# A change to a kernel

A Trainium2 kernel in raw Bass. Each change is traced through the code before it is run; then its result is given, and at the end why.

## The inputs

From the reference program:

~~~python
kernel_name = 'mk_gnn_preln_d2_gnn_r16_192b42'
~~~

The reference program's inputs, by name, type and shape:

~~~text
x: float32 [3125, 256]
src: int32 [100000]
dst: int32 [100000]
edge_attr_64: float32 [100000, 64]
edge_type_16: int32 [100000]
L0_gnn_W1: float32 [320, 256]
L0_gnn_b1: float32 [256]
L0_gnn_W2: float32 [256, 256]
L0_gnn_b2: float32 [256]
L0_gnn_Wg: float32 [320, 256]
L0_gnn_bg: float32 [256]
L0_gnn_gamma: float32 [256]
L0_gnn_beta: float32 [256]
L1_gnn_Wf: float32 [16, 256, 256]
L1_gnn_Wb: float32 [16, 256, 256]
L1_gnn_loop_weight: float32 [256, 256]
L1_gnn_forward_bias: float32 [256]
L1_gnn_backward_bias: float32 [256]
L1_gnn_self_bias: float32 [256]
~~~

## The kernel

This version passes the check below. Parts that the changes do not touch are left out, as marked.

~~~python
import concourse.bass as bass
from concourse import mybir
from contextlib import ExitStack
F32 = mybir.dt.float32
F32R = mybir.dt.float32r
I32 = mybir.dt.int32
ALU = mybir.AluOpType
ACT = mybir.ActivationFunctionType
AX = mybir.AxisListType
RMAX = bass.bass_isa.ReduceOp.max
P = 128
NODES, H, DE, RELS = 3125, 256, 64, 16
EDGES = 100000
NB = -(-NODES // P)
NPAD = NB * P
LAST = NODES - (NB - 1) * P
J = 4
SE = J * P
ST = -(-EDGES // SE)
COLS = ST * J
HK = H // P
AW = H + 2
NQ = RELS
EPS = 1e-5
NW = 15
OB = 6
SI = COLS // 8
S1 = 12
T1 = 2 * SI + NQ // 2 + 1
S2 = SI // 4 + 1
T2 = T1 + 2 * SI + 4
RG = 4
RI = P // RG
RR = COLS // RG
RP = ST // RG
GS = 4
QS = 24
# ... lines 38 to 40 left out
def gnn_program(nc, x, dst_l, src_l, typ_l, ea_t, W1, b1, W2, b2, Wg, bg, gamma, beta,
                Wrel, Wl, fbias, bbias, sbias, out):
    ptab = nc.dram_tensor("ptab", (NPAD, 2 * H), F32, kind="Internal").ap()
    proj = [nc.dram_tensor(f"proj{d}", (RELS * NPAD, H), F32, kind="Internal").ap() for d in range(2)]
    sorted1 = nc.dram_tensor("sorted1", (P, COLS), F32, kind="Internal").ap()
    sorted2 = nc.dram_tensor("sorted2", (P, COLS), F32, kind="Internal").ap()
    ctx = ExitStack()
    with ctx:
        def sb(name, shape, dt=F32):
            return ctx.enter_context(nc.sbuf_tensor(name, shape, dt))
        def pb(name, shape):
            return ctx.enter_context(nc.psum_tensor(name, shape, F32))
        def sem(name):
            return ctx.enter_context(nc.semaphore(name))
        res = sb("res", [P, NB, H])
        acc = sb("acc", [P, NB, AW])
        stats = sb("stats", [P, NB, 6])
        mv = sb("mv", [P, NB, 2])
        rstd = sb("rstd", [P, NB])
        nmr = sb("nmr", [P, NB])
        inv = sb("inv", [P, NB])
        eps_t = sb("eps_t", [P, 1])
        ones_c = sb("ones_c", [P, 1])
        ws = sb("ws", [P, 2, 2, 2 * H], F32R)
        w2s = ws[:, 0, :, :].rearrange("p c (k f) -> p c k f", k=HK)
        wbs = ws[:, 1, :, :]
        bias_k = sb("bias_k", [P, 2, H], F32R)
        ones_k = sb("ones_k", [P, P], F32R)
        fbias_b = sb("fbias_b", [P, H])
        some = sb("some", [P, NB])
        brow = sb("brow", [1, 2 * H])
        ones_row = sb("ones_row", [1, P])
        gamma_b = sb("gamma_b", [P, H])
        beta_b = sb("beta_b", [P, H])
        sbias_b = sb("sbias_b", [P, H])
        ident = sb("ident", [P, P])
        iota = sb("iota", [P, P])
        base = sb("base", [P, NB])
        dst_f = sb("dst_f", [P, COLS])
        src_f = sb("src_f", [P, COLS])
        row_src = sb("row_src", [P, COLS], I32)
        src_t = sb("src_t", [P, COLS], I32)
        key = sb("key", [P, COLS])
        srt = sb("srt", [P, COLS])
        row_dst = sb("row_dst", [P, COLS], I32)
# ... lines 86 to 90 left out
        fa = sb("fa", [P, 10240])
        pbuf = fa[:, 0:4096].rearrange("p (a j f) -> p a j f", a=2, j=J)
        gate = fa[:, 4096:6144].rearrange("p (a j f) -> p a j f", a=2, j=J)
        ea = fa[:, 8192:9216].rearrange("p (a e) -> p a e", a=2)
        dst_i, typ_i = (fa[:, n * COLS:(n + 1) * COLS].bitcast(I32) for n in range(2))
        wbraw = fa[:, 2400:2912]
        tstage = fa[:, 3072:4096].rearrange("p (a f) -> p a f", a=2)
        scr = [fa[:, 4096 + n * COLS:4096 + (n + 1) * COLS] for n in range(4)]
        w2raw = fa[:, 7232:7744]
        hTt = fa[:, 8192:8704].rearrange("p (a k n) -> p a k n", a=2, k=HK)
        wtop = fa[:, 9216:10240].rearrange("p (k f) -> p k f", k=HK)
        bias_raw = fa[0:2, 8704:8704 + 2 * H].rearrange("p (d f) -> p d f", d=2)
        gbuf = fa[:, 0:GS * J * AW].rearrange("p (a j f) -> p a j f", a=GS, j=J)
        pstage = [fa[:, 4224 + n * 512:4736 + n * 512].rearrange("p (r f) -> p r f", r=2) for n in range(5)]
        wlraw = fa[:, 7232:7744]
        src_blk = fa[:, 7232:7232 + COLS]
# ... lines 107 to 111 left out
        hr = sb("hr", [P, 16896], F32R)
        uT = hr[:, 0:4096].rearrange("p (a c k e) -> p a c k e", a=2, c=2, k=HK)
        eas = hr[:, 4096:5120].rearrange("p (a e) -> p a e", a=2)
        msg = hr[:, 5120:9216].rearrange("p (a c j f) -> p a c j f", a=2, c=2, j=J)
        onehot0 = hr[:, 9216:9216 + 3 * SE].rearrange("p (a j n) -> p a j n", a=3, j=J)
        hT = hr[:, 0:12800].rearrange("p (c k n) -> p c k n", c=2, k=HK)
        wsp = hr[:, 12800:16896].rearrange("p (a c k f) -> p a c k f", a=2, c=2, k=HK)
        slot_iota, slot_base = srt[:, 0:P].bitcast(I32), srt[:, P:P + NB].bitcast(I32)
        PARTS = ((1, 0), (0, 1), (0, 0))
        pu = pb("pu", [P, HK, SE])
        pg = pb("pg", [P, J, H])
        pc = pb("pc", [P, J, H])
        pa = pb("pa", [P, 2, SE])
        pslots = [pu[:, 0, :], pu[:, 1, :], pg[:, 0:2, :].rearrange("p j f -> p (j f)"),
                  pg[:, 2:4, :].rearrange("p j f -> p (j f)"), pc[:, 0:2, :].rearrange("p j f -> p (j f)")]
        s_memset = sem("s_memset")
        s_x = sem("s_x")
        s_xlast = sem("s_xlast")
        s_idx = sem("s_idx")
        s_w = sem("s_w")
        s_xzero = sem("s_xzero")
        s_dve = sem("s_dve")
        s_pool = sem("s_pool")
        s_go = sem("s_go")
        s_var = [sem(f"s_var{k}") for k in range(3)]
        s_std = [sem(f"s_std{k}") for k in range(3)]
        s_norm = [sem(f"s_norm{k}") for k in range(3)]
# ... lines 139 to 145 left out
        s_wlo = sem("s_wlo")
        s_h = [sem(f"s_h{k}") for k in range(3)]
        s_tr = [sem(f"s_tr{k}") for k in range(2)]
        s_hT = [sem(f"s_hT{k}") for k in range(2)]
        s_tab = sem("s_tab")
        s_tabc = sem("s_tabc")
        s_tabst = [sem(f"s_tabst{k}") for k in range(2)]
        s_wmm = [sem(f"s_wmm{k}") for k in range(2)]
        s_wall = [sem(f"s_wall{k}") for k in range(2)]
        s_win = [sem(f"s_win{k}") for k in range(2)]
        s_ready = sem("s_ready")
        s_sort = sem("s_sort")
        s_step = sem("s_step")
# ... lines 159 to 193 left out
        def past(s, n):
            return not isinstance(s, int) or s >= n
        def evacuate(eng, copy, q, b):
            n = b % 5
            eng.wait_ge(s_proj, NB * q + b + 1)
            if b >= 5:
                eng.wait_ge(s_pst[n], 16 * (5 * q + b // 5))
            elif past(q, 1):
                eng.wait_ge(s_pst[n], 16 * 5 * q)
            copy(pstage[n].rearrange("p r f -> p (r f)"), pslots[n]).then_inc(s_pev[n], 1)
        def supertiles(eng):
            yield 0, 0, 0
            yield 1, 1, 0
            with eng.Fori(0, ST // 2 - 1) as i:
                yield 2 * i + 2, 0, i + 1
                yield 2 * i + 3, 1, i + 1
        def windows_of(eng, k, s, n):
            _, words = nc.values_load_multi_w_load_instructions(
                win[k][0:1, bass.ds(s, n)], engines=(eng.engine,), min_val=0, max_val=(1 << 24) - 1,
                skip_runtime_bounds_check_because="the program packs them")
            return [(bounded(eng, w & 31), bounded(eng, (w >> 5) & 31), (w >> 10) & 0x3FFF) for w in words]
        def bounded(eng, v):
            return eng.snap(nc.s_assert_within(v, 0, NB - 1, skip_runtime_bounds_check_because="they are blocks' numbers"))
        def quads(eng):
            for n in range(GS):
                yield n, n, 0
            with eng.Fori(1, ST // GS) as i:
                for n in range(GS):
                    yield GS * i + n, n, i
        @block.sync
        def _(sp):
            for t, a in ((dst_i, dst_l), (src_t, src_l), (typ_i, typ_l)):
                sp.dma_start(t[:, :], a).then_inc(s_idx, 16)
            sp.dma_start(res[:, 0:NB - 1, :], x[0:(NB - 1) * P, :].rearrange("(b p) f -> p b f", p=P)).then_inc(s_x, 16)
            for n, w in enumerate((W1, Wg)):
                sp.dma_start(wtop[:, :, n * H:(n + 1) * H], w[0:H, :].rearrange("(k p) f -> p k f", p=P)).then_inc(s_w, 16)
                for h in range(2):
                    sp.dma_start(wbraw[h * DE:(h + 1) * DE, n * H:(n + 1) * H], w[H:H + DE, :]).then_inc(s_w, 16)
            sp.dma_start(w2raw.rearrange("p (k f) -> p k f", k=HK), W2.rearrange("(k p) f -> p k f", p=P)).then_inc(s_w, 16)
            sp.dma_start(brow[:, 0:H], b1).then_inc(s_w, 16)
            sp.dma_start(brow[:, H:2 * H], bg).then_inc(s_w, 16)
            for d, bias in enumerate((b2, bbias)):
                sp.dma_start(bias_raw[:, d, :], bias.to_broadcast([2, H])).then_inc(s_w, 16)
            for t, a in ((gamma_b, gamma), (beta_b, beta), (sbias_b, sbias), (fbias_b, fbias)):
                sp.dma_start(t[:, :], a.to_broadcast([P, H])).then_inc(s_w, 16)
            sp.wait_ge(s_xzero, 1)
            sp.dma_start(res[0:LAST, NB - 1, :], x[(NB - 1) * P:NODES, :]).then_inc(s_xlast, 16)
            for b in range(NB):
                sp.wait_ge(s_tabc, b + 1)
                sp.dma_start(ptab[b * P:(b + 1) * P, :], tstage[:, b % 2, :]).then_inc(s_tabst[b % 2], 16)
            sp.wait_ge(s_tab, NB)
            sp.wait_ge(s_ready, 1)
            for s, par, pair in supertiles(sp):
                if past(s, 2):
                    sp.wait_ge(s_eal, s - 1)
                for h in range(2):
# ... lines 250 to 253 left out
            def load_weights(q, par):
                for kk in range(HK):
                    sp.dma_start(wraw[:, par, kk, :, :],
                                 wv[bass.ds(q, 1), :, kk, :, :].rearrange("q p r f -> (q p) r f")).then_inc(s_wrel[par], 16)
            def store_projections(q, d):
                for b in range(NB):
                    n = b % 5
                    sp.wait_ge(s_pev[n], 5 * q + b // 5 + 1)
                    sp.dma_start(pv[d][bass.ds(q - d * (NQ // 2), 1), :, b, :, :].rearrange("q p r f -> (q p) r f"),
                                 pstage[n]).then_inc(s_pst[n], 16)
            def relations(i, d, last=False):
                for u in range(2):
                    q = 2 * i + u
                    store_projections(q, d)
                    if not last:
                        sp.wait_ge(s_wlo, q + 1)
                        load_weights(q + 2, u)
# ... lines 271 to 273 left out
            sp.wait_ge(s_add[0], ST)
            sp.dma_start(wlraw.rearrange("p (k f) -> p k f", k=HK), Wl.rearrange("(k p) f -> p k f", p=P)).then_inc(s_w2, 16)
            with sp.Fori(0, NQ // 4) as i:
                relations(i, 0)
# ... lines 278 to 297 left out
            for b in range(0, NB - 1, OB):
                sp.wait_ge(s_final, b + OB)
                sp.dma_start(out[b * P:(b + OB) * P, :].rearrange("(b p) f -> p b f", p=P), res[:, b:b + OB, :]).then_inc(s_out, 16)
            sp.wait_ge(s_final, NB)
            sp.dma_start(out[(NB - 1) * P:NODES, :], res[0:LAST, NB - 1, :]).then_inc(s_out, 16)
            sp.wait_ge(s_out, 16 * ((NB - 1) // OB + 1))
        @block.gpsimd
        def _(pool):
            nc.gpsimd.iota(slot_iota, pattern=[[1, P]], base=0, channel_multiplier=0)
            nc.gpsimd.iota(slot_base, pattern=[[P, NB]], base=0, channel_multiplier=0)
            nc.gpsimd.memset(ident[:, :], 0.0)
            nc.gpsimd.memset(ones_row[:, :], 1.0).then_inc(s_pool, 1)
            pool.wait_ge(s_pool, 1)
            nc.gpsimd.affine_select(out=ident[:, :], in_=ident[:, :], compare_op=ALU.not_equal, fill=1.0,
                                    base=0, pattern=[[-1, P]], channel_multiplier=1).then_inc(s_memset, 1)
            def reduce_windows(k):
                pool.wait_ge(s_wmm[k], 1)
                nc.gpsimd.partition_all_reduce(wall[k].rearrange("p a s -> p (a s)"),
                                               wred.rearrange("p a s -> p (a s)"), P, RMAX).then_inc(s_wall[k], 1)
            for k in range(3):
                for c, more in ((s_xoh[k], 0), (s_xagg[k], 0), (s_xadd[k], 1)):
                    pool.sem_inc(c, NB + more)
            reduce_windows(0)
            for k in range(2):
                pool.wait_ge(s_tabst[k], 16 * ((NB + 1 - k) // 2))
            pool.wait_ge(s_ready, 1)
            for s, n, rnd in quads(pool):
                if past(s, 2):
                    pool.wait_ge(s_u, s - 1)
                    pool.wait_ge(s_gsum, s - 1)
                pool.wait_ge(s_plan, GS // 2 * rnd + n // 2 + 1)
                pool.sem_inc(s_go, 1)
                for j in range(J):
                    pool.indirect_dma_start(pbuf[:, n % 2, j, :], None, ptab[:, :],
                                            bass.IndirectOffsetOnAxis(ap=slot[:, n, j:j + 1], axis=0)
                                            ).then_inc(s_gath[0][n % 2], 16)
            pool.wait_ge(s_zero[0], 1)
            for k in (1, 2):
                if k == 2:
                    reduce_windows(1)
                for n in range(5):
                    pool.wait_ge(s_pst[n], 16 * 5 * (NQ // 2) * k)
                for s, n, rnd in quads(pool):
                    if past(s, GS):
                        pool.wait_ge(s_add[k], s - GS + 1)
                    elif k == 2:
                        pool.wait_ge(s_add[1], ST)
                    pool.wait_ge(s_rows, (k - 1) * (ST // 2) + GS // 2 * rnd + n // 2 + 1)
                    pool.sem_inc(s_go, 1)
                    for j in range(J):
                        pool.indirect_dma_start(gbuf[:, n, j, 0:H], None, proj[k - 1][:, :],
                                                bass.IndirectOffsetOnAxis(ap=gslot[:, n, j:j + 1], axis=0)
                                                ).then_inc(s_gath[k][n], 16)
        @block.scalar
        def _(act):
            def sqrt_var(k):
                act.wait_ge(s_var[k], 1)
                nc.scalar.activation(rstd[:, :], mv[:, :, 1], ACT.Sqrt, bias=eps_t[:, 0:1]).then_inc(s_std[k], 1)
            def normalise(k, b, src, func):
                if b == 0:
                    act.wait_ge(s_norm[k], 1)
                nc.scalar.activation(acc[:, b, 0:H], src[:, b, 0:H], func, bias=nmr[:, b:b + 1],
                                     scale=rstd[:, b:b + 1]).then_inc(s_h[k], 1)
            sqrt_var(0)
            for b in range(NB):
                normalise(0, b, res, ACT.Relu)
            for b in range(NB):
                act.wait_ge(s_tab, b + 1)
                if b >= 2:
                    act.wait_ge(s_tabst[b % 2], 16 * (b // 2))
                nc.scalar.activation(tstage[:, b % 2, :], pu[:, b % 2, :], ACT.Copy).then_inc(s_tabc, 1)
            def features_high(s, par, pair):
                act.wait_ge(s_ea[par], 32 * (pair + 1))
                if past(s, 2):
                    act.wait_ge(s_u, s - 1)
                    act.wait_ge(s_g, s - 1)
                nc.scalar.copy(eas[:, par, :], ea[:, par, :]).then_inc(s_eah, 1)
            def relu_high(s, par):
                act.wait_ge(s_u, s + 1)
                if past(s, 2):
                    act.wait_ge(s_core, s - 1)
                for k in range(HK):
                    last = nc.scalar.activation(uT[:, par, 0, k, :], pu[:, k, :], ACT.Relu)
                last.then_inc(s_relu, 1)
            def gates(s, par):
                act.wait_ge(s_gsum, s + 1)
                nc.scalar.activation(gate[:, par, :, :], gate[:, par, :, :], ACT.Sigmoid).then_inc(s_gate, 1)
            def messages_high(s, par):
                act.wait_ge(s_msg, s + 1)
                if past(s, 2):
                    act.wait_ge(s_add[0], s - 1)
                nc.scalar.copy(msg[:, par, 0, :, :], gate[:, par, :, :]).then_inc(s_mhi, 1)
            def take_plan(s, n):
                nc.scalar.copy(slot[:, n:n + 2, :].rearrange("p a c -> p (a c)"),
                               src_t[:, bass.ds(J * s, 2 * J)]).then_inc(s_plan, 1)
            def l0_quad(r, first=False, last=False):
                for u in range(GS):
                    if u == 0:
# ... lines 396 to 416 left out
            def transposed_high(b):
                act.wait_ge(s_tr[1], b + 1)
                nc.scalar.copy(hT[:, 0, :, b * P:(b + 1) * P],
                               pa[:, b % 2, 0:H].rearrange("p (k n) -> p k n", k=HK)).then_inc(s_hhi, 1)
# ... lines 421 to 425 left out
            def relations(i, next_i, every=False):
                for u in range(2):
                    if next_i is True or u == 0:
                        weights_high(2 * i + u + 1, 1 - u, i + u)
                    for b in range(NB):
                        if every or b % 5 % 2 == 0:
                            evacuate(act, nc.scalar.copy, 2 * i + u, b)
            def weights_high(q, par, half):
                act.wait_ge(s_wrel[par], 16 * HK * (half + 1))
                if past(q, 2):
                    act.wait_ge(s_proj, NB * (q - 1))
                nc.scalar.copy(wsp[:, par, 0, :, :].rearrange("p k f -> p (k f)"),
                               wraw[:, par, :, :, :].rearrange("p k r f -> p (k r f)")).then_inc(s_whi, 1)
# ... lines 439 to 445 left out
            for b in range(NB):
                act.wait_ge(s_mean, b + 1)
                nc.scalar.copy(acc[:, b, :], iota[:, 0:1].to_broadcast([P, AW])).then_inc(s_zero[1], 1)
        @block.tensor
        def _(pe):
            def transposes(k, b):
                pe.wait_ge(s_h[2 * k], b + 1)
                if b >= 2:
                    pe.wait_ge(s_hT[k], b - 1)
                for kk in range(HK):
                    last = nc.tensor.transpose(pa[:, b % 2, kk * P:(kk + 1) * P], acc[:, b, kk * P:(kk + 1) * P], ident[:, :])
                last.then_inc(s_tr[k], 1)
            def table(b):
                pe.wait_ge(s_hT[0], b + 1)
                if b >= 2:
                    pe.wait_ge(s_tabc, b - 1)
                for kk in range(HK):
                    nc.tensor.matmul(pu[:, b % 2, :], hTt[:, b % 2, kk, :], wtop[:, kk, :], start=(kk == 0), stop=False)
                nc.tensor.matmul(pu[:, b % 2, :], ones_row[:, :], brow[:, :], start=False, stop=True).then_inc(s_tab, 1)
            def own(b):
                pe.wait_ge(s_hT[1], b + 1)
                if b >= 2:
                    pe.wait_ge(s_selfadd, b - 1)
                for n, (a, c) in enumerate(PARTS):
                    for kk in range(HK):
                        last = nc.tensor.matmul(pu[:, b % 2, 0:H], hT[:, a, kk, b * P:(b + 1) * P], w2s[:, c, kk, :],
                                                start=(n == kk == 0), stop=(n == 2 and kk == HK - 1))
                last.then_inc(s_self, 1)
            pe.wait_ge(s_memset, 1)
            transposes(0, 0)
            pe.wait_ge(s_w, 16 * NW)
            for b in range(NB):
                if b + 1 < NB:
                    transposes(0, b + 1)
                table(b)
            pe.wait_ge(s_tabc, NB)
            pe.wait_ge(s_ready, 1)
            def edge_products(s, par, pair):
# ... lines 484 to 515 left out
            def products(k, bank, at, parts, width):
                keys = onehot if k else onehot0
                todo = [(j, rows) for rows in parts for j in range(J)]
                for n, (j, rows) in enumerate(todo):
                    last = nc.tensor.matmul(pa[:, bank, 0:width], keys[:, at, j, :], rows[:, j, :],
                                            start=(n == 0), stop=(n == len(todo) - 1))
                return last
# ... lines 523 to 537 left out
            def sum_messages(s, par, w):
                sum_edges(0, s, par, [msg[:, par, c, :, :] for c in (1, 0)], (s_mlo, s + 1), H, w)
            def sum_messages_further(par, w):
                sum_further(0, par, [msg[:, par, c, :, :] for c in (1, 0)], H, w)
            def sum_projections(k, s, n, rnd, w):
                sum_edges(k, s, n % 2, [gbuf[:, n, :, :]], (s_gath[k][n], 16 * J * (rnd + 1)), AW, w)
                sum_further(k, n % 2, [gbuf[:, n, :, :]], AW, w)
# ... lines 545 to 583 left out
            def forward_relations(i):
                for u in range(2):
                    pe.wait_ge(s_wlo, 2 * i + u + 1)
                    for b in range(NB):
                        project(2 * i + u, u, b, 0)
# ... lines 589 to 604 left out
            pe.wait_ge(s_add[1], ST)
            pe.wait_ge(s_win[1], 1)
            for s, n, rnd in quads(pe):
                if n == 0:
# ... lines 609 to 611 left out
        def _(dve):
            n_link = [0]
            def link(ins):
                n_link[0] += 1
                ins.then_inc(s_dve, 1)
                dve.wait_ge(s_dve, n_link[0])
            def ln_statistics(k, src):
                for b in range(NB):
                    last = nc.vector.bn_stats(stats[:, b, :], src[:, b, 0:H])
                link(last)
                for b in range(NB):
                    last = nc.vector.bn_aggr(mv[:, b, :], stats[:, b, :])
                last.then_inc(s_var[k], 1)
                dve.wait_ge(s_std[k], 1)
                link(nc.vector.reciprocal(rstd[:, :], rstd[:, :]))
                nc.vector.scalar_tensor_tensor(out=nmr[:, :], in0=mv[:, :, 0], scalar=-1.0, in1=rstd[:, :],
                                               op0=ALU.mult, op1=ALU.mult).then_inc(s_norm[k], 1)
            def evacuate_hT(k, b):
                dve.wait_ge(s_tr[k], b + 1)
                pt = pa[:, b % 2, 0:H].rearrange("p (k n) -> p k n", k=HK)
                if k == 0:
                    if b >= 2:
                        dve.wait_ge(s_tab, b - 1)
                    nc.vector.tensor_copy(hTt[:, b % 2, :, :], pt).then_inc(s_hT[k], 1)
                else:
                    cols = slice(b * P, (b + 1) * P)
                    dve.wait_ge(s_hhi, b + 1)
                    nc.vector.tensor_tensor(hT[:, 1, :, cols], pt, hT[:, 0, :, cols], ALU.subtract).then_inc(s_hT[k], 1)
            def add_own(b):
                dve.wait_ge(s_self, b + 1)
                last = nc.vector.scalar_tensor_tensor(out=res[:, b, :], in0=pu[:, b % 2, 0:H], scalar=2.0,
                                                      in1=res[:, b, :], op0=ALU.mult, op1=ALU.add)
                last.then_inc(s_selfadd, 1)
            def window_extremes(k, blk):
                v = blk.rearrange("p (s j) -> p s j", j=J)
                nc.vector.tensor_reduce(wred[:, 0, :], v, AX.X, ALU.max)
                link(nc.vector.tensor_reduce(wred[:, 1, :], v, AX.X, ALU.min))
                nc.vector.tensor_scalar(wred[:, 1, :], wred[:, 1, :], -1.0, None, ALU.mult).then_inc(s_wmm[k], 1)
            def windows(k):
                dve.wait_ge(s_wall[k], 1)
                last, first_neg, extra, count = wall[k][0:1, 0, :], wall[k][0:1, 1, :], wex[k][:, 0, :], wex[k][:, 1, :]
                link(nc.vector.tensor_tensor(extra, last, first_neg, ALU.add))
                link(nc.vector.tensor_tensor_scan(count, extra, extra, float(NB), ALU.add, ALU.bypass))
                link(nc.vector.tensor_tensor(count, count, extra, ALU.subtract))
                link(nc.vector.tensor_tensor(count, count, first_neg, ALU.add))
                link(nc.vector.scalar_tensor_tensor(out=count, in0=count, scalar=32.0, in1=last, op0=ALU.mult, op1=ALU.add))
                nc.vector.scalar_tensor_tensor(out=win[k][:, :], in0=count, scalar=32.0, in1=first_neg,
                                               op0=ALU.mult, op1=ALU.subtract).then_inc(s_win[k], 1)
            nc.vector.memset(res[:, NB - 1, :], 0.0).then_inc(s_xzero, 1)
            nc.vector.memset(bias_k[:, :, :].bitcast(F32), 0.0)
            link(nc.vector.memset(ones_k[:, :].bitcast(F32), 1.0))
            nc.vector.memset(eps_t[:, :], EPS)
            link(nc.vector.memset(ones_c[:, :], 1.0))
            dve.wait_ge(s_memset, 1)
            nc.vector.tensor_copy(base[:, :], slot_base)
            link(nc.vector.tensor_copy(iota[:, :], slot_iota))
            dst_blk = row_src[:, :]
            dve.wait_ge(s_idx, 48)
            nc.vector.tensor_copy(dst_f[:, :], dst_i)
            nc.vector.tensor_copy(src_f[:, :], src_t[:, :])
            nc.vector.tensor_copy(scr[1], typ_i)
            link(nc.vector.tensor_scalar(dst_blk, dst_i, 7, None, ALU.logical_shift_right))
            nc.vector.tensor_copy(scr[0], dst_blk)
            link(nc.vector.tensor_scalar(scr[1], scr[1], float(NPAD), None, ALU.mult))
            window_extremes(0, scr[0])
            nc.vector.tensor_tensor(row_src[:, :], scr[1], src_f[:, :], ALU.add)
            nc.vector.tensor_tensor(row_dst[:, :], scr[1], dst_f[:, :], ALU.add)
            key_i = key[:, :].bitcast(I32)
            link(nc.vector.tensor_scalar(key_i, src_t[:, :], 4096, 16, ALU.bitwise_or, ALU.logical_shift_left))
            link(nc.vector.tensor_tensor(key_i, key_i, row_dst[:, :], ALU.bitwise_or))
            def split(parts, raw):
                link(nc.vector.tensor_copy(parts[0], raw))
                nc.vector.tensor_tensor(parts[1], raw, parts[0], ALU.subtract)
            def split_row(parts, raw):
                link(nc.vector.tensor_copy(parts, raw))
                link(nc.vector.tensor_tensor(raw, raw, parts, ALU.subtract))
                link(nc.vector.tensor_scalar(parts, parts, ident[0:2, 0:1], None, ALU.mult))
                link(nc.vector.scalar_tensor_tensor(out=parts, in0=raw, scalar=ident[0:2, 1:2], in1=parts,
                                                    op0=ALU.mult, op1=ALU.add))
            windows(0)
            dve.wait_ge(s_win[0], 1)
            dve.wait_ge(s_x, 16)
            dve.wait_ge(s_xlast, 16)
            ln_statistics(0, res)
            dve.wait_ge(s_w, 16 * NW)
            split([w2s[:, c, :, :].rearrange("p k f -> p (k f)") for c in range(2)], w2raw)
            split([wbs[:, c, :] for c in range(2)], wbraw)
            split_row(bias_k[0:2, :, :], bias_raw)
            for b in range(NB):
                evacuate_hT(0, b)
            nc.vector.memset(ones_c[:, :], 1.0).then_inc(s_ready, 1)
            dve.wait_ge(s_ready, 1)
            def add_gathered(s, par, pair):
                dve.wait_ge(s_g, s + 1)
                dve.wait_ge(s_gath[0][par], 16 * J * (pair + 1))
                if past(s, 2):
                    dve.wait_ge(s_mlo, s - 1)
                nc.vector.tensor_tensor(gate[:, par, :, :], pg[:, :, :], pbuf[:, par, :, H:2 * H], ALU.add).then_inc(s_gsum, 1)
            def features_low(s, par):
                dve.wait_ge(s_eah, s + 1)
                low = slice(DE, 2 * DE)
                nc.vector.tensor_tensor(eas[low, par, :], ea[low, par, :], eas[low, par, :], ALU.subtract).then_inc(s_eal, 1)
            def relu_low(s, par):
                dve.wait_ge(s_relu, s + 1)
                nc.vector.scalar_tensor_tensor(out=uT[:, par, 1, :, :], in0=pu[:, :, :], scalar=0.0, in1=uT[:, par, 0, :, :],
                                               op0=ALU.max, op1=ALU.subtract).then_inc(s_ulo, 1)
            def one_hot(k, s, par, keys, w):
                lo, hi, wx = w
                if past(s, 2):
                    dve.wait_ge(s_agg[k], s - 1)
                compare(k, par, lo, s, keys).then_inc(s_oh[k], 1)
            def compare(k, at, b, s, keys):
                nodes = iota[:, :].unsqueeze(1).to_broadcast([P, J, P])
                own_keys = keys[:, bass.ds(J * s, J)].unsqueeze(2).to_broadcast([P, J, P])
                return nc.vector.scalar_tensor_tensor(out=(onehot if k else onehot0)[:, at, :, :], in0=nodes, scalar=base[:, bass.ds(b, 1)],
                                                      in1=own_keys, op0=ALU.add, op1=ALU.is_equal)
            def messages(s, par):
                dve.wait_ge(s_core, s + 1)
                dve.wait_ge(s_gate, s + 1)
                nc.vector.tensor_tensor(gate[:, par, :, :], gate[:, par, :, :], pc[:, :, :], ALU.mult).then_inc(s_msg, 1)
            def messages_low(s, par):
                dve.wait_ge(s_mhi, s + 1)
                if past(s, 2):
                    dve.wait_ge(s_add[0], s - 1)
                nc.vector.tensor_tensor(msg[:, par, 1, :, :], gate[:, par, :, :], msg[:, par, 0, :, :],
                                        ALU.subtract).then_inc(s_mlo, 1)
            def add_sums(k, s, par, keys, width, w):
                lo, hi, wx = w
                def add_block(b):
                    dve.wait_ge(s_add[k], s + 1)
                    dve.wait_ge(s_xadd[k], wx + b)
                    dve.wait_ge(s_xagg[k], wx + b)
                    t = acc[:, bass.ds(b, 1), 0:width].rearrange("p o f -> p (o f)")
                    nc.vector.tensor_tensor(t, t, pa[:, 1 - par, 0:width], ALU.add).then_inc(s_xadd[k], 1)
# ... lines 746 to 771 left out
                def add_block(b):
                    dve.wait_ge(s_add[0], s + 1)
                    dve.wait_ge(s_xadd[0], wx + b)
                    dve.wait_ge(s_xagg[0], wx + b)
                    t = acc[:, bass.ds(b, 1), 0:H].rearrange("p o f -> p (o f)")
                    nc.vector.tensor_tensor(t, t, pa[:, 1 - par, 0:H], ALU.add).then_inc(s_xadd[0], 1)
# ... lines 778 to 793 left out
            messages_low(0, 0)
            def l0_pair(i, first=False, last=False):
                w = ([None] if first else []) + windows_of(dve, 0, 2 * i - 3 + first, 4 - first)
                for u in range(2):
# ... lines 798 to 817 left out
            add_further(ST - 2, 0, w[1])
            add_first(ST - 1, 1, w[2])
            add_further(ST - 1, 1, w[2])
            dve.wait_ge(s_xadd[0], w[2][2] + w[2][1] + 1)
            dve.wait_ge(s_add[0], ST)
            ln_statistics(1, acc)
            a, g = acc[:, :, 0:H], lambda t: t[:, :].unsqueeze(1).to_broadcast([P, NB, H])
            dve.wait_ge(s_h[1], NB)
            link(nc.vector.tensor_tensor(a, a, g(gamma_b), ALU.mult))
            link(nc.vector.tensor_tensor(a, a, g(beta_b), ALU.add))
            nc.vector.tensor_tensor(res[:, :, :], res[:, :, :], a, ALU.add).then_inc(s_x1, 1)
            dve.wait_ge(s_x1, 1)
            ln_statistics(2, res)
            dve.wait_ge(s_w2, 16)
            split([w2s[:, c, :, :].rearrange("p k f -> p (k f)") for c in range(2)], wlraw)
            nc.vector.memset(gbuf[:, :, :, H:AW], 1.0)
            link(nc.vector.memset(ones_c[:, :], 1.0))
            for b in range(NB):
                evacuate_hT(1, b)
                if b >= 1:
# ... lines 838 to 843 left out
            def weights_low(q, par):
                dve.wait_ge(s_whi, q + 1)
                nc.vector.tensor_tensor(wsp[:, par, 1, :, :].rearrange("p k f -> p (k f)"),
                                        wraw[:, par, :, :, :].rearrange("p k r f -> p (k r f)"),
                                        wsp[:, par, 0, :, :].rearrange("p k f -> p (k f)"), ALU.subtract).then_inc(s_wlo, 1)
            def sort_step(before, c):
                if not isinstance(before, int) or before > 0:
                    dve.wait_ge(s_sort, before)
                    dve.sem_inc(s_step, 1)
                top = tops[:, 8 * c:8 * c + 8]
                nc.vector.max(out=top, in_=key[:, :]).then_inc(s_sort, 1)
                dve.wait_ge(s_sort, before + 1)
                dve.sem_inc(s_step, 1)
                nc.vector.match_replace(out=key[:, :], in_to_replace=top, in_values=key[:, :], imm_value=0.0).then_inc(s_sort, 1)
            def keep_sorted(before, it, n):
                if not isinstance(it, int):
                    it = dve.snap(nc.s_assert_within(it, 0, SI - n, skip_runtime_bounds_check_because="the callers see to it"))
                dve.wait_ge(s_sort, before)
                nc.vector.tensor_copy(srt[:, bass.ds(8 * it, 8 * n)], tops[:, 0:8 * n]).then_inc(s_sort, 1)
# ... lines 863 to 869 left out
            def sort_rest():
                rest = SI - S1 * (NQ // 2)
                before = T1 - 2 * rest - 1
                for n in range(rest):
                    sort_step(before + 2 * n, n)
                keep_sorted(before + 2 * rest, SI - rest, rest)
# ... lines 876 to 889 left out
            def take_rows(k, s, n):
                table = row_src[:, :] if k == 1 else row_dst[:, :]
                if not isinstance(s, int):
                    s = dve.snap(nc.s_assert_within(s, 0, ST - 2, skip_runtime_bounds_check_because="an If sees to the last"))
                nc.vector.tensor_copy(gslot[:, n:n + 2, :].rearrange("p a j -> p (a j)"),
                                      table[:, bass.ds(J * s, 2 * J)]).then_inc(s_rows, 1)
# ... lines 896 to 975 left out
_INS = ['x', 'dst_l', 'src_l', 'typ_l', 'ea_t', 'W1', 'b1', 'W2', 'b2', 'Wg', 'bg', 'gamma', 'beta',
        'Wrel', 'Wl', 'fbias', 'bbias', 'sbias']
def kernel(**inputs):
# ... lines 979 to 981 left out
    def order(a, fill):
        a = np.asarray(a)
        full = np.full((ST * SE,) + a.shape[1:], fill, a.dtype)
        full[:EDGES] = a
        return full.reshape((ST, P, J) + a.shape[1:])
    named = {"x": inputs["x"]}
    for name, key, fill in (("dst_l", "dst", NPAD - 1), ("src_l", "src", NPAD - 1), ("typ_l", "edge_type_16", 0)):
# ... lines 989 to 996 left out
    for name, key in (("fbias", "forward_bias"), ("bbias", "backward_bias"), ("sbias", "self_bias")):
# ... lines 998 to 1000 left out
    for name in _INS:
        a = np.ascontiguousarray(named[name])
        arrays["in_" + name] = a
        args.append(nc.dram_tensor("in_" + name, a.shape, mybir.dt.from_np(a.dtype), kind="ExternalInput").ap())
    args.append(nc.dram_tensor("out_0", (NODES, H), F32, kind="ExternalOutput").ap())
# ... lines 1006 to 1009 left out
~~~

## The check

Each version is built for the chip and then run in the instruction-level simulator with its race detector on. The run must end, and the outputs must be finite and agree with the reference within bounds. A version can fail by a data race, a semaphore race, a deadlock, NaN or inf, wrong values, a read of memory that it has not written, or a refusal by the build. The simulator fills memory that was never written with NaN and refuses most reads of bytes that still belong to an earlier tile. The race detector takes semaphore waits and drains, with what follows from them, as order. Queue order serves between TensorE's matmuls and transposes, except in the row-tile case below; on another engine it does not order a compute instruction's write after an earlier compute instruction's read, whatever the distance. It also counts as data races, when nothing orders them, two engines on one PSUM bank and 32-partition quadrant, reads included; two matmuls from different row tiles of one tiling mode into one bank and quadrant; and two Pool instructions in which different Q7 cores both read or both write the same 16 partitions, the cores being counted from each operand's start partition. A wait on an engine's compute instruction covers its earlier compute instructions. Most reads of SBUF or PSUM bytes last written under another tensor's name are refused, padding included.

## Change 1, to the kernel above

~~~diff
--- before.py
+++ after.py
@@ -22,7 +22,9 @@
 AW = H + 2
 NQ = RELS
 EPS = 1e-5
-NW = 15
+NW = 11
+XA = 10
+TS = 4
 OB = 6
 SI = COLS // 8
 S1 = 12
@@ -68,8 +70,7 @@
         ones_k = sb("ones_k", [P, P], F32R)
         fbias_b = sb("fbias_b", [P, H])
         some = sb("some", [P, NB])
-        brow = sb("brow", [1, 2 * H])
-        ones_row = sb("ones_row", [1, P])
+        brow = sb("brow", [P, 2 * H])
         gamma_b = sb("gamma_b", [P, H])
         beta_b = sb("beta_b", [P, H])
         sbias_b = sb("sbias_b", [P, H])
@@ -94,10 +95,9 @@
         ea = fa[:, 8192:9216].rearrange("p (a e) -> p a e", a=2)
         dst_i, typ_i = (fa[:, n * COLS:(n + 1) * COLS].bitcast(I32) for n in range(2))
         wbraw = fa[:, 2400:2912]
-        tstage = fa[:, 3072:4096].rearrange("p (a f) -> p a f", a=2)
-        scr = [fa[:, 4096 + n * COLS:4096 + (n + 1) * COLS] for n in range(4)]
+        tstage = fa[:, 4096:4096 + TS * 512].rearrange("p (a f) -> p a f", a=TS)
+        scr = [fa[:, 1568:1568 + COLS], fa[:, 3072:3072 + COLS]]
         w2raw = fa[:, 7232:7744]
-        hTt = fa[:, 8192:8704].rearrange("p (a k n) -> p a k n", a=2, k=HK)
         wtop = fa[:, 9216:10240].rearrange("p (k f) -> p k f", k=HK)
         bias_raw = fa[0:2, 8704:8704 + 2 * H].rearrange("p (d f) -> p d f", d=2)
         gbuf = fa[:, 0:GS * J * AW].rearrange("p (a j f) -> p a j f", a=GS, j=J)
@@ -116,6 +116,8 @@
         onehot0 = hr[:, 9216:9216 + 3 * SE].rearrange("p (a j n) -> p a j n", a=3, j=J)
         hT = hr[:, 0:12800].rearrange("p (c k n) -> p c k n", c=2, k=HK)
         wsp = hr[:, 12800:16896].rearrange("p (a c k f) -> p a c k f", a=2, c=2, k=HK)
+        wtops = hr[:, 12800:14848].rearrange("p (c k f) -> p c k f", c=2, k=HK)
+        hTt = hr[:, 14848:15872].rearrange("p (a c k n) -> p a c k n", a=2, c=2, k=HK)
         slot_iota, slot_base = srt[:, 0:P].bitcast(I32), srt[:, P:P + NB].bitcast(I32)
         PARTS = ((1, 0), (0, 1), (0, 0))
         pu = pb("pu", [P, HK, SE])
@@ -125,7 +127,11 @@
         pslots = [pu[:, 0, :], pu[:, 1, :], pg[:, 0:2, :].rearrange("p j f -> p (j f)"),
                   pg[:, 2:4, :].rearrange("p j f -> p (j f)"), pc[:, 0:2, :].rearrange("p j f -> p (j f)")]
         s_memset = sem("s_memset")
-        s_x = sem("s_x")
+        s_x = [sem(f"s_xin{k}") for k in range(2)]
+        s_wt = sem("s_wt")
+        s_wthi = sem("s_wthi")
+        s_wtlo = sem("s_wtlo")
+        s_thi = sem("s_thi")
         s_xlast = sem("s_xlast")
         s_idx = sem("s_idx")
         s_w = sem("s_w")
@@ -149,7 +155,7 @@
         s_hT = [sem(f"s_hT{k}") for k in range(2)]
         s_tab = sem("s_tab")
         s_tabc = sem("s_tabc")
-        s_tabst = [sem(f"s_tabst{k}") for k in range(2)]
+        s_tabst = [sem(f"s_tabst{k}") for k in range(TS)]
         s_wmm = [sem(f"s_wmm{k}") for k in range(2)]
         s_wall = [sem(f"s_wall{k}") for k in range(2)]
         s_win = [sem(f"s_win{k}") for k in range(2)]
@@ -222,25 +228,15 @@
                     yield GS * i + n, n, i
         @block.sync
         def _(sp):
-            for t, a in ((dst_i, dst_l), (src_t, src_l), (typ_i, typ_l)):
-                sp.dma_start(t[:, :], a).then_inc(s_idx, 16)
-            sp.dma_start(res[:, 0:NB - 1, :], x[0:(NB - 1) * P, :].rearrange("(b p) f -> p b f", p=P)).then_inc(s_x, 16)
-            for n, w in enumerate((W1, Wg)):
-                sp.dma_start(wtop[:, :, n * H:(n + 1) * H], w[0:H, :].rearrange("(k p) f -> p k f", p=P)).then_inc(s_w, 16)
-                for h in range(2):
-                    sp.dma_start(wbraw[h * DE:(h + 1) * DE, n * H:(n + 1) * H], w[H:H + DE, :]).then_inc(s_w, 16)
-            sp.dma_start(w2raw.rearrange("p (k f) -> p k f", k=HK), W2.rearrange("(k p) f -> p k f", p=P)).then_inc(s_w, 16)
-            sp.dma_start(brow[:, 0:H], b1).then_inc(s_w, 16)
-            sp.dma_start(brow[:, H:2 * H], bg).then_inc(s_w, 16)
-            for d, bias in enumerate((b2, bbias)):
-                sp.dma_start(bias_raw[:, d, :], bias.to_broadcast([2, H])).then_inc(s_w, 16)
+            for c, (b0, b1_) in enumerate(((0, XA), (XA, NB - 1))):
+                sp.dma_start(res[:, b0:b1_, :], x[b0 * P:b1_ * P, :].rearrange("(b p) f -> p b f", p=P)).then_inc(s_x[c], 16)
+            sp.wait_ge(s_xzero, 1)
+            sp.dma_start(res[0:LAST, NB - 1, :], x[(NB - 1) * P:NODES, :]).then_inc(s_xlast, 16)
             for t, a in ((gamma_b, gamma), (beta_b, beta), (sbias_b, sbias), (fbias_b, fbias)):
                 sp.dma_start(t[:, :], a.to_broadcast([P, H])).then_inc(s_w, 16)
-            sp.wait_ge(s_xzero, 1)
-            sp.dma_start(res[0:LAST, NB - 1, :], x[(NB - 1) * P:NODES, :]).then_inc(s_xlast, 16)
             for b in range(NB):
                 sp.wait_ge(s_tabc, b + 1)
-                sp.dma_start(ptab[b * P:(b + 1) * P, :], tstage[:, b % 2, :]).then_inc(s_tabst[b % 2], 16)
+                sp.dma_start(ptab[b * P:(b + 1) * P, :], tstage[:, b % TS, :]).then_inc(s_tabst[b % TS], 16)
             sp.wait_ge(s_tab, NB)
             sp.wait_ge(s_ready, 1)
             for s, par, pair in supertiles(sp):
@@ -305,8 +301,7 @@
         def _(pool):
             nc.gpsimd.iota(slot_iota, pattern=[[1, P]], base=0, channel_multiplier=0)
             nc.gpsimd.iota(slot_base, pattern=[[P, NB]], base=0, channel_multiplier=0)
-            nc.gpsimd.memset(ident[:, :], 0.0)
-            nc.gpsimd.memset(ones_row[:, :], 1.0).then_inc(s_pool, 1)
+            nc.gpsimd.memset(ident[:, :], 0.0).then_inc(s_pool, 1)
             pool.wait_ge(s_pool, 1)
             nc.gpsimd.affine_select(out=ident[:, :], in_=ident[:, :], compare_op=ALU.not_equal, fill=1.0,
                                     base=0, pattern=[[-1, P]], channel_multiplier=1).then_inc(s_memset, 1)
@@ -318,8 +313,8 @@
                 for c, more in ((s_xoh[k], 0), (s_xagg[k], 0), (s_xadd[k], 1)):
                     pool.sem_inc(c, NB + more)
             reduce_windows(0)
-            for k in range(2):
-                pool.wait_ge(s_tabst[k], 16 * ((NB + 1 - k) // 2))
+            for k in range(TS):
+                pool.wait_ge(s_tabst[k], 16 * -(-(NB - k) // TS))
             pool.wait_ge(s_ready, 1)
             for s, n, rnd in quads(pool):
                 if past(s, 2):
@@ -350,22 +345,44 @@
                                                 ).then_inc(s_gath[k][n], 16)
         @block.scalar
         def _(act):
-            def sqrt_var(k):
-                act.wait_ge(s_var[k], 1)
-                nc.scalar.activation(rstd[:, :], mv[:, :, 1], ACT.Sqrt, bias=eps_t[:, 0:1]).then_inc(s_std[k], 1)
+            def sqrt_var(k, b0=0, b1_=NB):
+                act.wait_ge(s_var[k], 1 + (b0 > 0))
+                nc.scalar.activation(rstd[:, b0:b1_], mv[:, b0:b1_, 1], ACT.Sqrt, bias=eps_t[:, 0:1]).then_inc(s_std[k], 1)
             def normalise(k, b, src, func):
                 if b == 0:
                     act.wait_ge(s_norm[k], 1)
+                elif k == 0 and b == XA:
+                    act.wait_ge(s_norm[k], 2)
                 nc.scalar.activation(acc[:, b, 0:H], src[:, b, 0:H], func, bias=nmr[:, b:b + 1],
                                      scale=rstd[:, b:b + 1]).then_inc(s_h[k], 1)
-            sqrt_var(0)
+            for n, w in enumerate((W1, Wg)):
+                act.dma_start(wtop[:, :, n * H:(n + 1) * H], w[0:H, :].rearrange("(k p) f -> p k f", p=P)).then_inc(s_wt, 16)
+            for n, b in enumerate((b1, bg)):
+                act.dma_start(brow[:, n * H:(n + 1) * H], b.to_broadcast([P, H])).then_inc(s_wt, 16)
+            for t, a in ((dst_i, dst_l), (src_t, src_l), (typ_i, typ_l)):
+                act.dma_start(t[:, :], a).then_inc(s_idx, 16)
+            for n, w in enumerate((W1, Wg)):
+                for h in range(2):
+                    act.dma_start(wbraw[h * DE:(h + 1) * DE, n * H:(n + 1) * H], w[H:H + DE, :]).then_inc(s_w, 16)
+            act.dma_start(w2raw.rearrange("p (k f) -> p k f", k=HK), W2.rearrange("(k p) f -> p k f", p=P)).then_inc(s_w, 16)
+            for d, bias in enumerate((b2, bbias)):
+                act.dma_start(bias_raw[:, d, :], bias.to_broadcast([2, H])).then_inc(s_w, 16)
+            def table_high(b):
+                act.wait_ge(s_tr[0], b + 1)
+                if b >= 2:
+                    act.wait_ge(s_tab, b - 1)
+                nc.scalar.copy(hTt[:, b % 2, 0, :, :], pa[:, b % 2, 0:H].rearrange("p (k n) -> p k n", k=HK)).then_inc(s_thi, 1)
+            act.wait_ge(s_wt, 64)
+            nc.scalar.copy(wtops[:, 0, :, :], wtop).then_inc(s_wthi, 1)
+            sqrt_var(0, 0, XA)
+            normalise(0, 0, res, ACT.Relu)
+            normalise(0, 1, res, ACT.Relu)
             for b in range(NB):
-                normalise(0, b, res, ACT.Relu)
-            for b in range(NB):
-                act.wait_ge(s_tab, b + 1)
-                if b >= 2:
-                    act.wait_ge(s_tabst[b % 2], 16 * (b // 2))
-                nc.scalar.activation(tstage[:, b % 2, :], pu[:, b % 2, :], ACT.Copy).then_inc(s_tabc, 1)
+                if b + 2 == XA:
+                    sqrt_var(0, XA, NB)
+                if b + 2 < NB:
+                    normalise(0, b + 2, res, ACT.Relu)
+                table_high(b)
             def features_high(s, par, pair):
                 act.wait_ge(s_ea[par], 32 * (pair + 1))
                 if past(s, 2):
@@ -459,9 +476,11 @@
                 pe.wait_ge(s_hT[0], b + 1)
                 if b >= 2:
                     pe.wait_ge(s_tabc, b - 1)
-                for kk in range(HK):
-                    nc.tensor.matmul(pu[:, b % 2, :], hTt[:, b % 2, kk, :], wtop[:, kk, :], start=(kk == 0), stop=False)
-                nc.tensor.matmul(pu[:, b % 2, :], ones_row[:, :], brow[:, :], start=False, stop=True).then_inc(s_tab, 1)
+                for n, (a, c) in enumerate(PARTS):
+                    for kk in range(HK):
+                        last = nc.tensor.matmul(pu[:, b % 2, :], hTt[:, b % 2, a, kk, :], wtops[:, c, kk, :],
+                                                start=(n == kk == 0), stop=(n == 2 and kk == HK - 1))
+                last.then_inc(s_tab, 1)
             def own(b):
                 pe.wait_ge(s_hT[1], b + 1)
                 if b >= 2:
@@ -473,7 +492,7 @@
                 last.then_inc(s_self, 1)
             pe.wait_ge(s_memset, 1)
             transposes(0, 0)
-            pe.wait_ge(s_w, 16 * NW)
+            pe.wait_ge(s_wtlo, 1)
             for b in range(NB):
                 if b + 1 < NB:
                     transposes(0, b + 1)
@@ -615,24 +634,23 @@
                 n_link[0] += 1
                 ins.then_inc(s_dve, 1)
                 dve.wait_ge(s_dve, n_link[0])
-            def ln_statistics(k, src):
-                for b in range(NB):
+            def ln_statistics(k, src, b0=0, b1_=NB):
+                for b in range(b0, b1_):
                     last = nc.vector.bn_stats(stats[:, b, :], src[:, b, 0:H])
                 link(last)
-                for b in range(NB):
+                for b in range(b0, b1_):
                     last = nc.vector.bn_aggr(mv[:, b, :], stats[:, b, :])
                 last.then_inc(s_var[k], 1)
-                dve.wait_ge(s_std[k], 1)
-                link(nc.vector.reciprocal(rstd[:, :], rstd[:, :]))
-                nc.vector.scalar_tensor_tensor(out=nmr[:, :], in0=mv[:, :, 0], scalar=-1.0, in1=rstd[:, :],
+                dve.wait_ge(s_std[k], 1 + (b0 > 0))
+                link(nc.vector.reciprocal(rstd[:, b0:b1_], rstd[:, b0:b1_]))
+                nc.vector.scalar_tensor_tensor(out=nmr[:, b0:b1_], in0=mv[:, b0:b1_, 0], scalar=-1.0, in1=rstd[:, b0:b1_],
                                                op0=ALU.mult, op1=ALU.mult).then_inc(s_norm[k], 1)
             def evacuate_hT(k, b):
                 dve.wait_ge(s_tr[k], b + 1)
                 pt = pa[:, b % 2, 0:H].rearrange("p (k n) -> p k n", k=HK)
                 if k == 0:
-                    if b >= 2:
-                        dve.wait_ge(s_tab, b - 1)
-                    nc.vector.tensor_copy(hTt[:, b % 2, :, :], pt).then_inc(s_hT[k], 1)
+                    dve.wait_ge(s_thi, b + 1)
+                    nc.vector.tensor_tensor(hTt[:, b % 2, 1, :, :], pt, hTt[:, b % 2, 0, :, :], ALU.subtract).then_inc(s_hT[k], 1)
                 else:
                     cols = slice(b * P, (b + 1) * P)
                     dve.wait_ge(s_hhi, b + 1)
@@ -662,23 +680,6 @@
             link(nc.vector.memset(ones_k[:, :].bitcast(F32), 1.0))
             nc.vector.memset(eps_t[:, :], EPS)
             link(nc.vector.memset(ones_c[:, :], 1.0))
-            dve.wait_ge(s_memset, 1)
-            nc.vector.tensor_copy(base[:, :], slot_base)
-            link(nc.vector.tensor_copy(iota[:, :], slot_iota))
-            dst_blk = row_src[:, :]
-            dve.wait_ge(s_idx, 48)
-            nc.vector.tensor_copy(dst_f[:, :], dst_i)
-            nc.vector.tensor_copy(src_f[:, :], src_t[:, :])
-            nc.vector.tensor_copy(scr[1], typ_i)
-            link(nc.vector.tensor_scalar(dst_blk, dst_i, 7, None, ALU.logical_shift_right))
-            nc.vector.tensor_copy(scr[0], dst_blk)
-            link(nc.vector.tensor_scalar(scr[1], scr[1], float(NPAD), None, ALU.mult))
-            window_extremes(0, scr[0])
-            nc.vector.tensor_tensor(row_src[:, :], scr[1], src_f[:, :], ALU.add)
-            nc.vector.tensor_tensor(row_dst[:, :], scr[1], dst_f[:, :], ALU.add)
-            key_i = key[:, :].bitcast(I32)
-            link(nc.vector.tensor_scalar(key_i, src_t[:, :], 4096, 16, ALU.bitwise_or, ALU.logical_shift_left))
-            link(nc.vector.tensor_tensor(key_i, key_i, row_dst[:, :], ALU.bitwise_or))
             def split(parts, raw):
                 link(nc.vector.tensor_copy(parts[0], raw))
                 nc.vector.tensor_tensor(parts[1], raw, parts[0], ALU.subtract)
@@ -688,17 +689,62 @@
                 link(nc.vector.tensor_scalar(parts, parts, ident[0:2, 0:1], None, ALU.mult))
                 link(nc.vector.scalar_tensor_tensor(out=parts, in0=raw, scalar=ident[0:2, 1:2], in1=parts,
                                                     op0=ALU.mult, op1=ALU.add))
-            windows(0)
-            dve.wait_ge(s_win[0], 1)
-            dve.wait_ge(s_x, 16)
+            def store_table(b):
+                dve.wait_ge(s_tab, b + 1)
+                if b >= TS:
+                    dve.wait_ge(s_tabst[b % TS], 16 * (b // TS))
+                nc.vector.tensor_tensor(tstage[:, b % TS, :], pu[:, b % 2, :], brow[:, :], ALU.add).then_inc(s_tabc, 1)
+            dst_blk, key_i = row_src[:, :], key[:, :].bitcast(I32)
+            def edge_blocks():
+                dve.wait_ge(s_memset, 1)
+                nc.vector.tensor_copy(base[:, :], slot_base)
+                link(nc.vector.tensor_copy(iota[:, :], slot_iota))
+                dve.wait_ge(s_idx, 48)
+                link(nc.vector.tensor_scalar(dst_blk, dst_i, 7, None, ALU.logical_shift_right))
+                nc.vector.tensor_copy(scr[0], dst_blk)
+                link(nc.vector.tensor_copy(dst_f[:, :], dst_i))
+            def edge_tables():
+                nc.vector.tensor_copy(src_f[:, :], src_t[:, :])
+                link(nc.vector.tensor_copy(scr[1], typ_i))
+                link(nc.vector.tensor_scalar(scr[1], scr[1], float(NPAD), None, ALU.mult))
+            def edge_rows():
+                nc.vector.tensor_tensor(row_src[:, :], scr[1], src_f[:, :], ALU.add)
+                link(nc.vector.tensor_tensor(row_dst[:, :], scr[1], dst_f[:, :], ALU.add))
+            def edge_keys():
+                link(nc.vector.tensor_scalar(key_i, src_t[:, :], 4096, 16, ALU.bitwise_or, ALU.logical_shift_left))
+                link(nc.vector.tensor_tensor(key_i, key_i, row_dst[:, :], ALU.bitwise_or))
+            dve.wait_ge(s_x[0], 16)
+            ln_statistics(0, res, 0, XA)
+            dve.wait_ge(s_wthi, 1)
+            nc.vector.tensor_tensor(wtops[:, 1, :, :], wtop, wtops[:, 0, :, :], ALU.subtract).then_inc(s_wtlo, 1)
+            dve.wait_ge(s_x[1], 16)
             dve.wait_ge(s_xlast, 16)
-            ln_statistics(0, res)
-            dve.wait_ge(s_w, 16 * NW)
-            split([w2s[:, c, :, :].rearrange("p k f -> p (k f)") for c in range(2)], w2raw)
-            split([wbs[:, c, :] for c in range(2)], wbraw)
-            split_row(bias_k[0:2, :, :], bias_raw)
+            ln_statistics(0, res, XA, NB)
             for b in range(NB):
                 evacuate_hT(0, b)
+                if b >= 1:
+                    store_table(b - 1)
+                if b == 2:
+                    edge_blocks()
+                elif b == 4:
+                    window_extremes(0, scr[0])
+                elif b == 6:
+                    edge_tables()
+                elif b == 8:
+                    edge_rows()
+                elif b == 10:
+                    edge_keys()
+                elif b == 12:
+                    windows(0)
+                elif b == 14:
+                    dve.wait_ge(s_w, 16 * NW)
+                    split([wbs[:, c, :] for c in range(2)], wbraw)
+                elif b == 16:
+                    split([w2s[:, c, :, :].rearrange("p k f -> p (k f)") for c in range(2)], w2raw)
+                elif b == 18:
+                    split_row(bias_k[0:2, :, :], bias_raw)
+            store_table(NB - 1)
+            dve.wait_ge(s_win[0], 1)
             nc.vector.memset(ones_c[:, :], 1.0).then_inc(s_ready, 1)
             dve.wait_ge(s_ready, 1)
             def add_gathered(s, par, pair):
~~~

### Trace

1. The diff in order, with no judgement.
 - Constants: NW 15→11, XA=10, TS=4.
 - `brow` becomes [P, 512] and `ones_row` goes.
 - In `fa`: `tstage` moves to 4096:6144 with 4 slots, `scr` becomes 1568:2352 and 3072:3856, and `hTt` leaves.
 - In `hr`: `wtops` 12800:14848 and `hTt` 14848:15872, both F32R with high and low parts.
 - Semaphores: `s_x` becomes two; `s_wt`, `s_wthi`, `s_wtlo`, `s_thi` are new; `s_tabst` becomes four.
 - SP: x arrives in two chunks, then the last block; weight and index loads leave; table stores use slot b % 4.
 - Pool: `s_pool` now rides on the ident memset; the `s_tabst` waits are recounted.
 - ACT: it issues the weight and index DMAs, splits `sqrt_var` and `normalise` at block 10, and gains `table_high`.
 - PE: `table` becomes six F32R products without the bias product; its preliminary wait is `s_wtlo`.
 - DVE: `ln_statistics` is split; `evacuate_hT(0, b)` writes the low part; `store_table` adds `brow`; the index work is interleaved.

2. Constants and space. NB=25, LAST=53, ST=196, COLS=784. `s_w` now gets 4 on SP plus 4+1+2 on ACT, making 11, equal to NW. `s_wt` gets 2+2 DMAs, making 64, which matches `act.wait_ge(s_wt, 64)`. `brow` already took its row of bytes on all partitions, so SBUF shrinks by `ones_row`'s 512 bytes per partition.

3. `fa` overlaps. dst_i 0:784, typ_i 784:1568, scr[0] 1568:2352, wbraw 2400:2912, scr[1] 3072:3856, tstage 4096:6144, w2raw 7232:7744, bias_raw 8704:9216 and wtop 9216:10240 are disjoint. In `hr`, `wtops` and `hTt` lie above `onehot0`'s end at 10752. They share bytes with `wsp`, which belongs to the relations phase.

4. Pool's store counts. For k=0, -(-(25)//4)=7 stores; for k=1..3, 6 each; total 25. The counts are exact.

5. Does the first chunk of statistics progress? DVE waits `s_x[0]` 16, does blocks 0..9 and raises `s_var[0]` to 1. ACT first does `nc.scalar.copy(wtops[:, 0, :, :], wtop)`, which needs DMAs only. Then `sqrt_var(0, 0, XA)` waits `s_var[0]` ≥ 1+0 and sets `s_std[0]` to 1. DVE's `dve.wait_ge(s_std[k], 1 + (b0 > 0))` asks 1 and passes. `s_norm[0]` becomes 1 and ACT normalises blocks 0 and 1. This part runs.

6. DVE next waits `s_wthi` 1 (given), writes the low part of `wtops`, and raises `s_wtlo`. It waits for `s_x[1]` and `s_xlast`, fed by SP; the latter needs `s_xzero` from DVE's early memset. It then enters `ln_statistics(0, res, XA, NB)`: blocks 10..24, `s_var[0]`=2. Now `dve.wait_ge(s_std[0], 2)`. Who gives the second `s_std[0]`? `sqrt_var(0, XA, NB)` on ACT.

7. Where does ACT reach that call? In its loop, under `if b + 2 == XA:`, so at b=8, after `table_high(0)` to `table_high(7)`. Are those eight trips possible while DVE stands at the `s_std` wait? By trip:
 - b=0: `normalise(0, 2, ...)`, then `table_high(0)` waits `s_tr[0]` ≥ 1. PE's `transposes(0, 0)` needs `s_h[0]` ≥ 1, already given. `s_thi` becomes 1.
 - b=1: `normalise(0, 3, ...)`, then `table_high(1)` waits `s_tr[0]` ≥ 2. PE passes `pe.wait_ge(s_wtlo, 1)` and does `transposes(0, 1)`, where the b ≥ 2 wait is not taken. `s_thi` becomes 2.
 - b=2: `normalise(0, 4, ...)`, then `table_high(2)` waits `s_tr[0]` ≥ 3.

8. Can PE give `s_tr[0]`=3? After `transposes(0, 1)` its loop runs `table(0)`, whose first line is `pe.wait_ge(s_hT[0], b + 1)`, that is 1. `s_hT[0]` is raised only by `evacuate_hT(0, b)` on DVE. Even without `table(0)` in front, `transposes(0, 2)` waits `s_hT[0]` ≥ 1. In DVE's order, `for b in range(NB): evacuate_hT(0, b)` comes after `ln_statistics(0, res, XA, NB)` returns. DVE has not returned.

9. The cycle is therefore: DVE waits `s_std[0]` ≥ 2, from ACT's trip b=8; ACT stands in trip b=2 at `s_tr[0]` ≥ 3; PE stands at `s_hT[0]` ≥ 1; DVE would give that only after its own wait. Could a third party increment one of these? SP and Pool's printed lines do not touch `s_std`, `s_tr` or `s_hT`. The omitted ACT lines come later on ACT's queue or inside later functions, and the omitted DVE and PE functions belong to the edge phase or to phases after it. ACT's queue is strict FIFO according to the Trainium skill's PSUM page, so the later `sqrt_var` cannot jump forward.

10. Could the old order have hidden this? Formerly the complete `ln_statistics(0, res)` met an immediate `sqrt_var(0)`, ahead of any wait on PE. The split placed eight PE-dependent trips before the second square root, which is the new dependency. Moving XA's data earlier in time changes nothing, as the wait depends on counts.

11. Is a race met before the stop? `rstd` and `nmr` are written by disjoint column ranges, ordered by `s_var`, `s_std`, `link` and `s_norm`. `table_high(0)` and `(1)` read banks of `pa` after their own `s_tr`; PE is then writing the other bank. DVE reads no PSUM yet. `wtops` high is written by ACT and read by DVE behind `s_wthi`. `eps_t` is covered by a `link` ahead of `s_var`. The ident memset to affine_select step keeps its `s_pool` wait. Nothing unordered appears in this prefix.

12. Operands on the stopped path are ordinary: F32R outputs of copy and subtract, and two SBUF inputs both starting at partition 0. `pu[:, b % 2, :]` is one 512-column bank. No refusal follows from the printed lines.

13. Weighing: the three-engine cycle of steps 6 to 9 holds on every schedule and occurs before any table row is made. Expect the run to stop with DVE on `s_std[0]`, ACT on `s_tr[0]` and PE on `s_hT[0]`. The forecast is a deadlock.

Verdict before the run: it deadlocks (chance of passing: 2 in 100).

### Result

The version deadlocked.

~~~text
DeadlockException: Deadlock detected!
simulate(): machine quiescent with 20 timeline(s) still parked — deadlock:
  Core 0: DVE waits for ACT, ACT waits for PE, PE waits for DVE.
  The program has branches, so an instruction said to be still to come may never run.
  Core 0: DVE is stuck at I-8440 (Reciprocal, kernel.py:645): s_std0 (Sem117) is 1 and must be >= 2. ACT I-1648 (Activation, kernel.py:350) would add 1, but comes 17 instructions after
~~~

## Trying a fix

Steps 6 to 9 found this: DVE I-8440, the `reciprocal` of the second `ln_statistics`, has `s_std0` at 1 and needs 2, and ACT's I-1648 is the late `sqrt_var(0, XA, NB)`. That call must precede the first `table_high` trip which needs `s_hT[0]`.

~~~diff
--- before.py
+++ after.py
@@ -378,7 +378,6 @@
             normalise(0, 0, res, ACT.Relu)
             normalise(0, 1, res, ACT.Relu)
+            sqrt_var(0, XA, NB)
             for b in range(NB):
-                if b + 2 == XA:
-                    sqrt_var(0, XA, NB)
                 if b + 2 < NB:
                     normalise(0, b + 2, res, ACT.Relu)
~~~

The second square root now waits only for `s_var[0]` at 2, which DVE gives without PE, so `s_std[0]` reaches 2 and DVE enters its evacuations. The first statistics stay ordered, since `s_norm[0]` at 1 is awaited before this call. The loop's `s_tr`, `s_thi`, `s_hT`, `s_tab` and `s_tabc` counts advance together, and each `tstage` slot waits for its store. Left-out buffers sharing bytes with the moved regions are the main remaining risk. Chance of passing: 84 in 100.

The patched version passed the check.

The run confirms that the moved call breaks the ring; the patched version was not run on a chip. It cures the fault and gives up an overlap: blocks 2 to 9 and the first `table_high` trips now wait for the second chunk's statistics. "must precede" is too strong: a DVE wait for `s_std[0]` moved behind `evacuate_hT(0, 5)` would, by the printed waits, also open it (not run).

## Why change 1 failed

The deciding rule comes from the code's waits and in-order queues: a wait cannot be met by work that stands behind it, through other engines, in the same queue. A chip would hang too: the Trainium skill's page on hangs lists unsatisfiable semaphore waits as a cause. The original kernel called `sqrt_var(0)` before any ACT wait on PE.

The trace in hindsight. The forecast of a deadlock was right. Steps 6 to 8 decided it, and the recounts of step 2's 11 `s_w` loads and step 4's 25 table stores hold.

Step 11 is false in one detail: "PE is then writing the other bank" does not hold for `table_high(1)`, since by then PE has finished `transposes(0, 1)` and can write nothing while parked in `table(0)`.

Step 9 guessed about left-out lines with "the omitted DVE and PE functions belong to the edge phase"; the result settles that no unseen line supplies the increment in time. The trace named no second fault, and the patched version's pass showed none behind the first.

To carry over. When a change puts work that one engine waits for at a later place in another engine's queue, as here the second half's `sqrt_var` in a pipelined loop, list the waits that the other engine meets before that work and check that none needs, through any engine, work queued behind the first engine's wait for the result.
